# A change to a kernel

A Trainium2 kernel in raw Bass. Each change is traced through the code before it is run; then its result is given, and at the end why.

## The inputs

The reference program's inputs, by name, type and shape:

~~~text
x: float32 [16, 256, 512]
ctx_2048: float32 [16, 256, 512]
L0_attn_Wq: float32 [512, 1024]
L0_attn_Wk: float32 [512, 256]
L0_attn_Wv: float32 [512, 256]
L0_attn_Wo: float32 [1024, 512]
L0_attn_lambda_q1: float32 [32]
L0_attn_lambda_k1: float32 [32]
L0_attn_lambda_q2: float32 [32]
L0_attn_lambda_k2: float32 [32]
L0_attn_gn_w: float32 [1024]
L0_attn_gn_b: float32 [1024]
L0_xattn_QW: float32 [256, 256]
L0_xattn_Qb: float32 [256]
L0_xattn_KW: float32 [256, 256]
L0_xattn_Kb: float32 [256]
L0_xattn_VW: float32 [256, 256]
L0_xattn_Vb: float32 [256]
L0_ffn_router_w: float32 [64, 512]
L0_ffn_w1: float32 [64, 192, 512]
L0_ffn_v1: float32 [64, 192, 512]
L0_ffn_w2: float32 [64, 192, 512]
~~~

## The kernel

This version passes the check below. Parts that the changes do not touch are left out, as marked.

~~~python
import math
from contextlib import ExitStack
import numpy as np
import concourse.bass as bass
from concourse import mybir
FP32 = mybir.dt.float32
BF16 = mybir.dt.bfloat16
I32 = mybir.dt.int32
ALU = mybir.AluOpType
ACT = mybir.ActivationFunctionType
AX = mybir.AxisListType
P = 128
B, T, D = 16, 256, 512
H, KV, DH = 16, 4, 32
TT = T // P
KC = D // P
HD = 2 * DH
# ... lines 18 to 24 stand in the diff
ROW = D + EXPERTS
PAIRS = EXPERTS // 2
QUADS = PAIRS // 2
# ... lines 28 to 30 left out
SCALE = 1.0 / math.sqrt(DH)
MASKED = 1e30
STEPS = [0, 0, 10, 5, 9]
HALFWAY = [0, 0, 2, 3, 9]
SLOTS = 8
W13, W2A, W2B = 2 * KC * 2 * FF, 2 * D, D
# ... lines 37 to 46 stand in the diff
             ("wo_sb", [P, UNITS, D]), ("oT", [P, UNITS, T]),
             ("wx_sb", [P, 3, TT, T]), ("ct", [P, TT, D]), ("xn2", [P, TT, D]), ("qx", [P, 2, D])]
AT, SLAB = {}, 0
for _name, _shape in SLAB_PLAN:
    AT[_name] = SLAB
    SLAB += 4 * math.prod(_shape[1:])
SLOT_AT = [n * SLOT_BYTES for n in range(6)] + [AT["wo_sb"], AT["wx_sb"]]
assert AT["qT"] == 3 * SLOT_BYTES and AT["wo_sb"] == 6 * SLOT_BYTES and AT["wx_sb"] >= 7 * SLOT_BYTES
assert SLAB == AT["wx_sb"] + SLOT_BYTES
class Ring:
    def __init__(self, banks, names, before, lead, per, r):
        self.names, self.done, self.at = names, 0, {}
        before = dict(before)
        for n, name in enumerate(names):
            bank = banks[(lead + n) % len(banks)]
# ... lines 62 to 64 left out
    def __getitem__(self, name):
        bank, turn = self.at[name]
# ... lines 67 to 70 left out
        return self[name]
    def ended(self):
        assert self.done == len(self.names)
# ... lines 74 to 83 stand in the diff
        sums[0], sums[1] = ["gvar", "kx0", "kx1"], ["wo0", "wo1", "vx0", "route0", "route1"]
    for s in range(UNITS + 2):
        if s2 and 1 <= s <= UNITS:
# ... lines 87 to 94 stand in the diff
    def __init__(self, key, stages, used):
        self.key, self.stages, self.names = key, stages, turn_names(stages)
        self.before = [dict(u) for u in used[0]]
        self.lead = list(used[1])
        repeats = B - 3 if key == "loop" else 1
        for k, names in enumerate(self.names):
            banks = self.BANKS[k]
            assert key != "loop" or len(names) % len(banks) == 0
            for n in range(len(names)):
                bank = banks[(self.lead[k] + n) % len(banks)]
                used[0][k][bank] = used[0][k].get(bank, 0) + repeats
            used[1][k] = (self.lead[k] + repeats * len(names)) % len(banks)
    def at(self, r):
        r = r if self.key == "loop" else None
        return [Ring(self.BANKS[k], names, self.before[k], self.lead[k], len(names) // len(self.BANKS[k]), r)
                for k, names in enumerate(self.names)]
    def first(self, stage):
        return self.key == stage - 2
def all_rounds():
    used = ([{}, {}], [0, 0])
    stages = {-1: (1,), 0: (1, 2), 1: (1, 2, 3), "loop": (1, 2, 3, 4), B - 1: (2, 3, 4), B: (3, 4), B + 1: (4,)}
    return {key: Round(key, s, used) for key, s in stages.items()}
ROUNDS = all_rounds()
class Place:
    def __init__(self, nc, slab, base):
        self.nc, self.slab, self.base = nc, slab, base
# ... lines 121 to 127 stand in the diff
        stack.enter_context(nc.sbuf_tensor("slab", [P, SLAB // 4], FP32))
        place = Place(nc, SLAB, base)
        w_slot = [place.at(f"w_slot{n}", [P, WPAIR], at) for n, at in enumerate(SLOT_AT)]
        w_in = [[stack.enter_context(nc.semaphore(f"{name}_in{n}")) for n in range(SLOTS)] for name in ("w13", "w2")]
# ... lines 132 to 138 stand in the diff
    to = w_slot[k % SLOTS][:, 0:W13].rearrange("p (a n) -> p a n", a=2)
    sp.dma_start(to, wexp[k, 0:2].rearrange("a p n -> p a n")).then_inc(w_in[0][k % SLOTS], 16)
def load_output(sp, w_slot, wexp, w_in, k):
# ... lines 142 to 153 stand in the diff
    ident = tab[:, IDENT:IDENT + P]
    ident_b = sb("ident_b", [P, P], BF16)
    tri_b = sb("tri_b", [P, 2, P], BF16)
    average, spread = sb("average", [P, DH]), sb("spread", [P, P])
    gnw, gnb = sb("gnw", [P, UNITS]), sb("gnb", [P, UNITS])
    half = sb("half", [P, UNITS])
    prod, dots, lam, neglam = sb("prod", [P, 2, DH]), sb("dots", [P, 2]), sb("lam", [P, 2]), sb("neglam", [P, 1])
# ... lines 161 to 167 stand in the diff
    kx, vx = sb("kx", [P, 2, D]), sb("vx", [P, 4, T])
    pr, prT = sb("pr", [P, 4, D]), sb("prT", [P, 4, D])
    row = sb("row", [P, TT, ROW])
    rT = sb("rT", [P, KC, T])
    st6, mv, ve, rstd = sb("st6", [P, 6, 6]), sb("mv", [P, 6, 2]), sb("ve", [P, 6]), sb("rstd", [P, 6])
    low, den, rden = (sb(n, [P, 2, 8]) for n in ("low", "den", "rden"))
    cmul = sb("cmul", [P, 2, 4])
    go6, gmv = sb("go6", [P, UNITS, 6]), sb("gmv", [P, UNITS, 2])
# ... lines 176 to 180 left out
    consts_in, later_in = sem("consts_in"), sem("later_in")
    wqkv_in = [sem(f"wqkv_in{n}") for n in range(3)]
    made = sem("made")
    zeroed, spare_done = sem("zeroed"), sem("spare_done")
    lam_exp = sem("lam_exp")
    x_in, xT_in, ctx_in, x1_load = sem("x_in"), sem("xT_in"), sem("ctx_in"), sem("x1_load")
    averager = sem("averager")
    chunks_in, part_in, mean_in, centred = sem("chunks_in"), sem("part_in"), sem("mean_in"), sem("centred")
    full = {n: sem(f"bank{n}_full") for n in range(4, 8)}
# ... lines 190 to 196 stand in the diff
    gstat, gdev_in, groot, gdone = sem("gstat"), sem("gdev_in"), sem("groot"), [sem("gdone_first"), sem("gdone_later")]
    xmax, xnorm = sem("xmax"), sem("xnorm")
    row_in, rmax_in = sem("row_in"), sem("rmax_in")
    sorted_in = sem("sorted_in")
    out_done, row_done = sem("out_done"), sem("row_done")
    step = [None] + [sem(f"step{n}") for n in range(1, 5)]
    def begin(eng, ring, name):
        bank, turn = ring.next(name)
        eng.wait_ge(free[bank], turn)
        return psum[:, bank, :], full[bank]
    def filled(eng, ring, name):
        bank, turn = ring[name]
        eng.wait_ge(full[bank], turn)
        return psum[:, bank, :], free[bank]
    def emptied(eng, ring, name):
        bank, turn = ring[name]
        eng.wait_ge(free[bank], turn + 1)
    def rounds(fori, body, halves=False):
        loop = ROUNDS["loop"]
# ... lines 216 to 231 left out
    def _(sp):
        def rows_of(a, i):
            return a[bass.ds(i * T, T), :].rearrange("(t p) d -> p t d", p=P)
# ... lines 235 to 238 left out
        sp.dma_start(tab[:, :], tabs).then_inc(consts_in, 16)
        sp.dma_start(col[:, :], cols).then_inc(consts_in, 16)
        projection(1)
        sp.dma_start(xT[:, :, :], xturn[0]).then_inc(xT_in, 16)
        projection(2)
        sp.dma_start(xt[:, :, :], rows_of(x, 0)).then_inc(x_in, 16)
        for dst, src in ((wo_sb[:, :, :], wo), (wx_sb[:, :, :, :], wx), (wr_sb[:, :, :], wr)):
            sp.dma_start(dst, src).then_inc(later_in, 16)
        sp.dma_start(ct[:, :, :], rows_of(ctx, 0)).then_inc(ctx_in, 16)
# ... lines 248 to 250 left out
        def weights(n):
            load_hidden(sp, w_slot, wexp, w_in, n)
            load_output(sp, w_slot, wexp, w_in, n)
        def body(r, rd, more=True):
            turns, sums = rd.at(r)
            if 3 in rd.stages:
                b = r - 1
                if not rd.first(3):
# ... lines 259 to 261 left out
                    alone(sp)
                    bank, turn = turns["rT1"]
                    sp.wait_ge(full[bank], turn)
# ... lines 265 to 272 stand in the diff
                bank, turn = ROUNDS[B - 1].at(B - 1)[1][f"pv{UNITS - 1}"]
                sp.wait_ge(full[bank], turn)
                for n in range(3, 6):
                    weights(n)
                bank, turn = sums["wo1"]
                sp.wait_ge(full[bank], turn)
                weights(6)
                bank, turn = sums["vx1"]
                sp.wait_ge(full[bank], turn)
                weights(7)
            if 4 in rd.stages:
# ... lines 284 to 302 stand in the diff
                sp.dma_start(rows_of(out, r - 1), x1[:, :, :]).then_inc(out_done, 16)
        for r in range(-1, 2):
            body(r, ROUNDS[r])
# ... lines 306 to 310 left out
        sp.wait_ge(out_done, 16 * B)
        sp.wait_ge(row_done, 16 * B)
    @block.gpsimd
    def _(pool):
        nc.gpsimd.memset(average[:, :], 1.0 / D).then_inc(averager, 1)
        nc.gpsimd.memset(spread[:, :], 1.0 / DH).then_inc(averager, 1)
# ... lines 317 to 321 left out
        def body(r, rd, part="ab", more=True):
            turns, sums = rd.at(r)
            s1, s2, s3 = (n in rd.stages for n in (1, 2, 3))
            def root(later, b, n):
                k, per = 2 * later + n, (2 * TT if later else TT)
                pool.wait_ge(stats[later], b * per + (n + 1))
                alone(pool)
# ... lines 329 to 342 stand in the diff
                for t in range(TT):
                    for h in range(2):
                        s, k = slice(t * P, P + 2 * t * P), 4 * t + 2 * h
# ... lines 346 to 365 left out
            if s3:
                root(1, r - 1, 1)
            for s in range(2, UNITS):
# ... lines 369 to 382 stand in the diff
                nc.gpsimd.tensor_copy(v[:, :, :], v_next[:, :, :]).then_inc(v_in, 1)
        rounds(nc.gpsimd.Fori, body, halves=True)
    @block.scalar
    def _(act):
        def body(r, rd, part="ab", more=True):
            turns, sums = rd.at(r)
            s1, s2, s3, s4 = (n in rd.stages for n in (1, 2, 3, 4))
# ... lines 390 to 397 left out
                ins.then_inc(head_done[h], 1)
            def turned(j):
                for h in range(2):
# ... lines 401 to 409 stand in the diff
            def context_key(n):
                ps, freed = filled(act, sums, f"kx{n}")
                nc.scalar.activation(kx[:, n, :], ps, ACT.Identity, bias=col[:, KB + n:KB + n + 1]).then_inc(freed, 1)
            def query(n):
                ps, freed = filled(act, sums, f"qx{n}")
                nc.scalar.activation(qx[:, n, :], ps, ACT.Identity, bias=neg_qb[:, n:n + 1], scale=-1.0).then_inc(freed, 1)
            def context_weights(q):
# ... lines 417 to 419 left out
                bank, _ = sums[f"x{q}"]
                nc.scalar.activation(pr[:, q, :], psum[:, bank, :], ACT.Exp, bias=lowx[:, q:q + 1], scale=-1.0,
                                     accum_out=denx[:, q:q + 1]).then_inc(free[bank], 1)
            def route(t):
                act.wait_ge(rmax_in, (r - 2) * TT + (t + 1))
                bank, k = sums[f"route{t}"][0], 2 * TT + t
                nc.scalar.activation(pexp[:, t, :], psum[:, bank, 0:EXPERTS], ACT.Exp, bias=rnm[:, t:t + 1],
                                     scale=rstd[:, k:k + 1], accum_out=rden1[:, t:t + 1]).then_inc(free[bank], 1)
# ... lines 428 to 432 left out
            def unit(s, between=None):
                if s2 and s < UNITS:
                    exponentials(s, 1)
                if between:
                    between()
                if s2 and s + 1 < UNITS:
                    exponentials(s + 1, 0)
                if s2 and 1 <= s <= UNITS:
                    turned(s - 1)
# ... lines 442 to 444 left out
            def gap2():
                if s4:
                    act.wait_ge(sorted_in, (r - 2) * (2 * CAP // 8) + 1)
# ... lines 448 to 456 stand in the diff
                        context_weights(q)
            last = s3 and not s1 and not s2
            if "a" in part:
                if rd.key == -1:
                    for n in range(3):
                        act.wait_ge(chunks_in, n + 1)
                        nc.scalar.copy(part_sum[:, n % 2, :], psum[:, n % 2, :]).then_inc(part_in, 1)
                    act.wait_ge(made, 3)
# ... lines 465 to 468 left out
                if rd.key == 0:
                    ps, freed = filled(act, sums, "cpw")
                    nc.scalar.copy(part_sum[:, 0, 0:EXPERTS], ps[:, 0:EXPERTS]).then_inc(freed, 1)
# ... lines 472 to 481 left out
                    route(0)
                    route(1)
                unit(1)
# ... lines 485 to 491 stand in the diff
            if last:
                gap2()
# ... lines 494 to 503 stand in the diff
            if s2:
                exponentials(UNITS - 1, 1)
            if s3:
                halves(sums, "vx1", vx[:, 2:4, :])
            if s2:
                turned(UNITS - 2)
# ... lines 510 to 524 stand in the diff
        vec = nc.vector
        dve.wait_ge(consts_in, 16 * 2)
        vec.tensor_tensor(prod[:, 0, :], col[:, LAM:LAM + DH], col[:, LAM + DH:LAM + 2 * DH], ALU.mult)
        vec.tensor_tensor(prod[:, 1, :], col[:, LAM + 2 * DH:LAM + 3 * DH], col[:, LAM + 3 * DH:LAM + 4 * DH],
                          ALU.mult).then_inc(made, 1)
# ... lines 530 to 533 left out
        vec.tensor_copy(tri_b[:, :, :], tab[:, TRI:TRI + 2 * P].rearrange("p (a b) -> p a b", a=2)).then_inc(made, 1)
        dve.wait_ge(made, 2)
        vec.tensor_reduce(dots[:, :], prod[:, :, :], AX.X, ALU.add).then_inc(made, 1)
        vec.tensor_copy(keycol[:, :], tab[:, KEY0:KEY0 + TT]).then_inc(made, 1)
        def constants_later():
            dve.wait_ge(lam_exp, 1)
            vec.scalar_tensor_tensor(out=neglam[:, :], in0=lam[:, 1:2], scalar=LAMBDA_INIT, in1=lam[:, 0:1],
                                     op0=ALU.subtract, op1=ALU.subtract).then_inc(made, 1)
            dve.wait_ge(made, 5)
            dve.wait_ge(zeroed, 3)
        def body(r, rd, part="ab", more=True):
# ... lines 545 to 552 left out
            def measure(later, n, src, b):
                k = 2 * later + n
                vec.bn_stats(st6[:, k, :], src).then_inc(measured[later], 1)
                per = 2 * TT if later else TT
                dve.wait_ge(measured[later], b * per + (n + 1))
                alone(dve)
                vec.bn_aggr(mv[:, k, :], st6[:, k, :]).then_inc(stats[later], 1)
            def normalise(later, n, src, dst, b):
                k, per = 2 * later + n, (2 * TT if later else TT)
                dve.wait_ge(rooted[later], b * per + (n + 1))
                vec.tensor_scalar(dst, src, mv[:, k, 0:1], rstd[:, k:k + 1], ALU.subtract, ALU.mult).then_inc(normed[later], 1)
# ... lines 564 to 591 stand in the diff
                    at = 4 * t + 2 * h
                    ins = vec.tensor_reduce(low[:, j % 2, at:at + 2], psum[:, 2 * h:2 * h + 2, t * P:P + 2 * t * P],
                                            AX.X, ALU.min)
                ins.then_inc(head_low[h], 1)
            def reciprocals(j):
# ... lines 597 to 599 left out
                vec.tensor_scalar(cmul[:, j % 2, :], rd_[:, :, 1], neglam[:, 0:1], None, ALU.mult).then_inc(share_in, 1)
# ... lines 601 to 610 left out
            def collected(j):
                ps, freed = filled(dve, sums, f"pv{j}")
                vec.bn_stats(go6[:, j, :], ps[:, 0:T])
                vec.tensor_copy(oT[:, j, :], ps[:, 0:T]).then_inc(freed, 1)
            def unit(s):
                if s2 and s < UNITS:
                    lowest(s, 1)
                if s2 and 1 <= s <= UNITS:
                    difference(s - 1)
                if s2 and s + 1 < UNITS:
                    lowest(s + 1, 0)
                if s2 and 2 <= s < UNITS + 2:
                    collected(s - 2)
                if s2 and s < UNITS:
                    reciprocals(s)
# ... lines 626 to 673 left out
            def lowest_context(*queries):
                if s3:
                    for q in queries:
                        ps, _ = filled(dve, sums, f"x{q}")
                        vec.tensor_reduce(lowx[:, q:q + 1], ps, AX.X, ALU.min).then_inc(xmax, 1)
# ... lines 679 to 706 left out
            def first_half():
# ... lines 708 to 742 left out
                if s4:
                    for t in range(TT):
# ... lines 745 to 749 left out
                        vec.scalar_tensor_tensor(out=rnm[:, t:t + 1], in0=rmx[:, t:t + 1], scalar=-1.0, in1=rstd[:, k:k + 1],
                                                 op0=ALU.mult, op1=ALU.mult).then_inc(rmax_in, 1)
# ... lines 752 to 775 left out
            unit(2)
            if s3 and not last:
# ... lines 778 to 808 stand in the diff
            sort(*end)
            mixed(0)
# ... lines 811 to 818 left out
            unit(9)
            if s2:
# ... lines 821 to 832 stand in the diff
        rounds(nc.vector.Fori, body, halves=True)
        dve.wait_ge(sorted_in, B * (2 * CAP // 8) + 1)
    @block.tensor
    def _(pe):
        for n in range(4, 8):
            pe.sem_inc(free[n], 1)
        def mm(out_, lhsT, rhs, start, stop):
            return nc.tensor.matmul(out_, lhsT, rhs, start=start, stop=stop)
        def body(r, rd):
            turns, sums = rd.at(r)
            s1, s2, s3, s4 = (n in rd.stages for n in (1, 2, 3, 4))
            def turn(name, pieces):
                ps, done = begin(pe, turns, name)
                for n, piece in enumerate(pieces):
                    ins = nc.tensor.transpose(ps[:, n * P:(n + 1) * P], piece, ident)
                ins.then_inc(done, 1)
            def product(name, groups, n=BANK):
                ps, done = begin(pe, sums, name)
                for g, pairs in enumerate(groups):
                    for k, (lhsT, rhs) in enumerate(pairs):
                        ins = mm(ps[:, g * n:(g + 1) * n], lhsT, rhs, k == 0, k == len(pairs) - 1)
                ins.then_inc(done, 1)
            def scores(pairs):
# ... lines 856 to 862 left out
                for t in range(TT):
                    for j, q in maps:
# ... lines 865 to 867 left out
                        if t == 1:
                            ins.then_inc(head_full[q // 2], 1)
# ... lines 870 to 873 left out
            def weigh(j):
# ... lines 875 to 878 left out
                ps, done = begin(pe, sums, f"pv{j}")
                for k in range(TT):
                    for h in range(2):
                        g = 2 * (j // 4) + h
                        ins = nc.tensor.matmul(ps[h * HD:(h + 1) * HD, k * P:T], v[:, k, g * HD:(g + 1) * HD],
                                               diffT[:, j % 2, h, k * T:k * T + T - k * P], start=(k == 0), stop=(k == 1),
                                               skip_group_check=True)
# ... lines 886 to 899 stand in the diff
            def turn_weights(q):
                pe.wait_ge(xnorm, (r - 1) * 4 + (q + 1))
# ... lines 902 to 909 stand in the diff
                ps, done = begin(pe, sums, f"x{q}")
                mm(ps, qx[:, 0, q * P:(q + 1) * P], kx[:, 0, :], True, False)
                mm(ps, qx[:, 1, q * P:(q + 1) * P], kx[:, 1, :], False, True).then_inc(done, 1)
            heads = tab[:, HEADS:HEADS + P]
            def chunk_sums(n):
                pe.wait_ge(wqkv_in[n], 16)
                if n >= 2:
                    pe.wait_ge(part_in, n - 1)
                for c in range(KC):
                    ins = nc.tensor.matmul(psum[c * DH:(c + 1) * DH, n % 2, :], average[:, :], wqkv_sb[:, c, n * BANK:(n + 1) * BANK],
                                           start=True, stop=True, skip_group_check=True)
                ins.then_inc(chunks_in, 1)
            def means(n):
                pe.wait_ge(part_in, n + 1)
                if n >= 2:
                    pe.wait_ge(centred, n - 1)
                mm(psum[:, 2 + n % 2, :], spread[:, :], part_sum[:, n % 2, :], True, True).then_inc(mean_in, 1)
            def visit(s):
# ... lines 928 to 933 stand in the diff
                    weigh(j)
            def late(s):
                if s2 and 1 <= s <= UNITS:
                    turn_difference(s - 1)
            def turn_result():
                for t in range(TT):
                    pe.wait_ge(measured[1], (r - 2) * (2 * TT) + (TT + t + 1))
# ... lines 941 to 991 left out
            def turn_keys():
                pe.wait_ge(row_in, r - 1)
                ps, done = begin(pe, turns, "keyT")
# ... lines 995 to 997 left out
                ins.then_inc(done, 1)
            visit(2)
            collect(0)
            if s4 and not last:
# ... lines 1002 to 1015 stand in the diff
                for n in range(2):
                    product(f"qx{n}", [[(wx_sb[:, 0, t, n * P:(n + 1) * P], xn2[:, t, :]) for t in range(TT)]])
            if last:
                turn_keys()
# ... lines 1020 to 1026 stand in the diff
                    emptied(pe, sums, name)
                context_scores(0)
                context_scores(1)
# ... lines 1030 to 1044 stand in the diff
                turn_weights(0)
                turn_weights(1)
            collect(5)
            if s3:
                context_v(1)
            late(7)
            if s3:
# ... lines 1052 to 1064 stand in the diff
                emptied(pe, sums, "vx0")
                emptied(pe, sums, "vx1")
# ... lines 1067 to 1086 stand in the diff
                ring.ended()
        rounds(nc.tensor.Fori, body)
    block_context.__exit__(None, None, None)
def experts(nc, st, psum, wexp, out, table, toks, found, tab, w_slot, w_in):
    def sb(name, shape, dt=FP32):
        return st.enter_context(nc.sbuf_tensor(name, shape, dt))
    def sem(name):
        return st.enter_context(nc.semaphore(name))
# ... lines 1095 to 1376 left out
def constants():
    tabs = np.zeros((P, TAB), np.float32)
    tabs[:, IDENT:IDENT + P] = np.eye(P)
    tri = np.where(np.arange(P)[None, :] > np.arange(P)[:, None] % HD, MASKED, 0.0)
    tabs[:, TRI:TRI + 2 * P] = np.tile(tri, (1, 2))
# ... lines 1382 to 1394 stand in the diff
    tabs[1:EXPERTS:2, SPARE:SPARE + CAP] += P
    for n in range(2):
        tabs[:, SPCOL + n] = TOKENS + n * P + np.arange(P)
    return tabs
def chunks(w):
    return np.ascontiguousarray(w.reshape(-1, P, w.shape[-1]).transpose(1, 0, 2))
def kernel(x, ctx_2048, L0_attn_Wq, L0_attn_Wk, L0_attn_Wv, L0_attn_Wo, L0_attn_lambda_q1, L0_attn_lambda_k1,
# ... lines 1402 to 1405 left out
    heads = np.array([[4 * (2 * (j // 4) + h) + j % 4 for h in range(2)] for j in range(UNITS)]).reshape(-1)
    pairs = np.concatenate([np.arange(0, DH, 2), np.arange(1, DH, 2)])
    inner = np.concatenate([i * DH + pairs for i in range(2)])
    q_cols = (heads[:, None] * HD + inner[None, :]).reshape(-1)
    k_cols = (np.arange(KV)[:, None] * HD + inner[None, :]).reshape(-1)
# ... lines 1411 to 1415 left out
    cols = np.concatenate([columns(a["L0_attn_gn_w"][o_rows]), columns(a["L0_attn_gn_b"][o_rows]),
# ... lines 1417 to 1423 left out
    wexp = np.concatenate([w13.reshape(PAIRS, P, W13), w2a.reshape(PAIRS, P, W2A), w2b.reshape(PAIRS, P, W2B)], axis=2)
    wexp = wexp.reshape(PAIRS, P, 3, THIRD).transpose(0, 2, 1, 3)
    arrays = {
# ... lines 1427 to 1433 stand in the diff
        "cols": cols,
        "tabs": constants(),
        "wexp": wexp,
    }
    arrays = {k: np.ascontiguousarray(v) for k, v in arrays.items()}
    nc = bacc.Bacc("TRN2", target_bir_lowering=False, num_devices=1)
    args = [nc.dram_tensor(k, v.shape, FP32, kind="ExternalInput").ap() for k, v in arrays.items()]
# ... lines 1441 to 1446 stand in the diff
~~~

## The check

Each version is built for the chip and then run in the instruction-level simulator with its race detector on. The run must end, and the outputs must be finite and agree with the reference within bounds. A version can fail by a data race, a semaphore race, a deadlock, NaN or inf, wrong values, a read of memory that it has not written, or a refusal by the build. The simulator fills memory that was never written with NaN and refuses most reads of bytes that still belong to an earlier tile. The race detector takes semaphore waits and drains, with what follows from them, as order. Queue order serves between TensorE's matmuls and transposes, except in the row-tile case below; on another engine it does not order a compute instruction's write after an earlier compute instruction's read, whatever the distance. It also counts as data races, when nothing orders them, two engines on one PSUM bank and 32-partition quadrant, reads included; two matmuls from different row tiles of one tiling mode into one bank and quadrant; and two Pool instructions in which different Q7 cores both read or both write the same 16 partitions, the cores being counted from each operand's start partition. A wait on an engine's compute instruction covers its earlier compute instructions. Most reads of SBUF or PSUM bytes last written under another tensor's name are refused, padding included.

## Change 1, to the kernel above

~~~diff
--- before.py
+++ after.py
@@ -18,7 +18,8 @@
 UNITS = H // 2
 NQK = 2 * H * DH + 2 * KV * DH
 NQKV = NQK + KV * HD
-ROPE_PARTS = [(0, 512), (512, 512), (1024, 256)]
+BLOCKS = 5
+OTHER = [d ^ DH // 2 for d in range(DH)]
 BANK = 512
 EXPERTS, TOPK, FF, CAP = 64, 8, 192, 64
 TOKENS = B * T
@@ -37,10 +38,10 @@
 WPAIR = W13 + W2A + W2B
 THIRD = WPAIR // 3
 SLOT_BYTES = WPAIR * 4
-IDENT, TRI, HEADS, COS, SIN, KEY0, SPARE, SPCOL, TAB = 0, 128, 384, 512, 640, 768, 770, 834, 836
+IDENT, TRI, HEADS, COS, SIN, KEY0, SPARE, SPCOL, TAB = 0, 128, 384, 512, 768, 1024, 1026, 1090, 1092
 GW, GB, QB, KB, VB, LAM, COLS = 0, 8, 16, 18, 20, 22, 150
 SLAB_PLAN = [("wqkv_sb", [P, KC, NQKV]), ("xt", [P, TT, D]), ("part", [P, 2, BANK]), ("xT", [P, KC, T]),
-             ("rope1", [P, 2, BANK]), ("rope2", [P, 2, BANK]), ("qk", [P, TT, NQK]),
+             ("rope1", [P, 2, 2, T]), ("rope2", [P, 2, 2, T]), ("rope_k", [P, 2, 2, T]), ("rbc", [P, T]), ("cosr", [P, T]), ("sinr", [P, T]), ("gap", [P, 768]),
              ("qT", [P, UNITS, T]), ("kT", [P, 2, T]), ("ex", [P, 2, 4, 3 * P]), ("diff", [P, 2, 2, 3 * P]),
              ("diffT", [P, 2, 2, 3 * P]), ("spare", [P, 2048]), ("v", [P, TT, KV * HD]), ("v_next", [P, TT, KV * HD]),
              ("pad", [P, 2048]),
@@ -74,10 +75,10 @@
 def turn_names(stages):
     s1, s2, s3, s4 = (n in stages for n in (1, 2, 3, 4))
     last = s3 and not s1 and not s2
-    turns = [["rT0", "rT1"] * s4, [], ["keyT"] * s4, [], [], [], [], ["pT0", "pT1"] * s3, [], ["qT3"] * s1]
-    sums = [["gvar", "kx0", "kx1", "vx0"] * s3, ["route0", "route1"] * s4 + ["wo0", "wo1"] * s3, ["qa0", "qb0"] * s1,
-            ["kv0"] * s1 + ["qx0", "qx1"] * s3, ["qa1"] * s1 + ["x0", "x1"] * s3, ["qb1"] * s1 + ["x2", "x3"] * s3,
-            ["kv1"] * s1, ["vx1"] * s3, ["h0"] * s3, ["gmean"] * s2 + ["h1"] * s3]
+    turns = [["rT0", "rT1"] * s4, [], ["keyT"] * s4, [], [], [], [], ["pT0", "pT1"] * s3, [], ["gmean"] * s2]
+    sums = [["gvar", "kx0", "kx1", "vx0"] * s3, ["route0", "route1"] * s4 + ["wo0", "wo1"] * s3, ["v0", "rp4"] * s1,
+            ["rp0"] * s1 + ["qx0", "qx1"] * s3, ["rp1"] * s1 + ["x0", "x1"] * s3, ["rp2"] * s1 + ["x2"] * s3,
+            ["v1"] * s1 + ["x3"] * s3, ["vx1"] * s3, ["h0"] * s3, ["rp3"] * s1 + ["h1"] * s3]
     if stages == (1, 2):
         sums[0] = ["cpw", "cmw"]
     if last:
@@ -87,8 +88,7 @@
             turns[s] += [f"dT{s - 1}{h}" for h in range(2)]
         if s2 and 2 <= s:
             sums[s] = [f"pv{s - 2}"] + sums[s]
-    turns[UNITS - 1] += ["pT2", "pT3"] * s3 + ["kT", "qT0"] * s1
-    turns[UNITS] += ["qT1", "qT2"] * s1
+    turns[UNITS - 1] += ["pT2", "pT3"] * s3
     return sum(turns, []), sum(sums, [])
 class Round:
     BANKS = ([4, 5], [6, 7])
@@ -121,7 +121,7 @@
     def at(self, name, shape, offset):
         assert offset + 4 * math.prod(shape[1:]) <= self.slab, name
         return self.nc.alloc_sbuf_tensor_at(name, shape, FP32, offset=self.base + offset)
-def build(nc, x, xturn, ctx, wqkv, wo, wx, wr, cols, tabs, wexp, out, table, toks):
+def build(nc, x, xturn, ctx, wqkv, wo, wx, wr, cols, tabs, wexp, out, table, toks, factors):
     with ExitStack() as stack:
         psum = stack.enter_context(nc.psum_tensor("psum", [P, 8, BANK], FP32))
         base = (nc.sbuf_base + 31) // 32 * 32
@@ -132,7 +132,7 @@
         found = stack.enter_context(nc.sbuf_tensor("found", [EXPERTS, CAP], FP32))
         tab = stack.enter_context(nc.sbuf_tensor("tab", [P, TAB], FP32))
         with ExitStack() as st:
-            attention(nc, st, psum, place, x, xturn, ctx, wqkv, wo, wx, wr, cols, tabs, wexp, out, table, found, tab, w_slot, w_in)
+            attention(nc, st, psum, place, x, xturn, ctx, wqkv, wo, wx, wr, cols, tabs, wexp, out, table, factors, found, tab, w_slot, w_in)
         with ExitStack() as st:
             experts(nc, st, psum, wexp, out, table, toks, found, tab, w_slot, w_in)
 def load_hidden(sp, w_slot, wexp, w_in, k):
@@ -142,12 +142,12 @@
     sp.dma_start(w_slot[k % SLOTS][:, W13:WPAIR], wexp[k, 2]).then_inc(w_in[1][k % SLOTS], 16)
 def alone(eng):
     eng.nop(nofuse=True)
-def attention(nc, st, psum, place, x, xturn, ctx, wqkv, wo, wx, wr, cols, tabs, wexp, out, table, found, tab, w_slot, w_in):
+def attention(nc, st, psum, place, x, xturn, ctx, wqkv, wo, wx, wr, cols, tabs, wexp, out, table, factors, found, tab, w_slot, w_in):
     def sb(name, shape, dt=FP32):
         return st.enter_context(nc.sbuf_tensor(name, shape, dt))
     def sem(name):
         return st.enter_context(nc.semaphore(name))
-    slab = {name: place.at(name, shape, AT[name]) for name, shape in SLAB_PLAN if name not in ("pad", "spare")}
+    slab = {name: place.at(name, shape, AT[name]) for name, shape in SLAB_PLAN if name not in ("pad", "spare", "gap")}
     wqkv_sb, wo_sb, wx_sb = slab["wqkv_sb"], slab["wo_sb"], slab["wx_sb"]
     wr_sb = sb("wr_sb", [P, KC, EXPERTS])
     col = sb("col", [P, COLS])
@@ -161,7 +161,8 @@
     keycol, neg_qb = sb("keycol", [P, TT]), sb("neg_qb", [P, 2])
     keys = sb("keys", [EXPERTS, CAP + T])
     xt, ct, xn2, xT, part_sum = (slab[n] for n in ("xt", "ct", "xn2", "xT", "part"))
-    rope1, rope2, qk, qT, kT = (slab[n] for n in ("rope1", "rope2", "qk", "qT", "kT"))
+    rope1, rope2, rope_k, qT, kT = (slab[n] for n in ("rope1", "rope2", "rope_k", "qT", "kT"))
+    rbc, cosr, sinr = (slab[n] for n in ("rbc", "cosr", "sinr"))
     v, v_next, ex, diff, diffT = (slab[n] for n in ("v", "v_next", "ex", "diff", "diffT"))
     oT, qx = slab["oT"], slab["qx"]
     x1 = sb("x1", [P, TT, D])
@@ -190,7 +191,9 @@
     free = {n: sem(f"bank{n}_free") for n in range(4, 8)}
     measured, stats, ve_in, rooted, normed = ([sem(f"{n}_{m}") for m in ("first", "later")]
                                               for n in ("measured", "stats", "ve_in", "rooted", "normed"))
-    k_roped, rope_sum = sem("k_roped"), sem("rope_sum")
+    rope_sum, tabled = sem("rope_sum"), sem("tabled")
+    factors_out, factors_in = sem("factors_out"), sem("factors_in")
+    sine_in, k_shuffled = sem("sine_in"), sem("k_shuffled")
     v_in = sem("v_in")
     head_full, head_low, head_done = ([sem(f"head{h}_{n}") for h in range(2)] for n in ("full", "low", "done"))
     share_in, shared, diff_in = sem("share_in"), sem("shared"), sem("diff_in")
@@ -265,8 +268,7 @@
                     alone(sp)
                 sp.dma_start(x1[:, :, :], rows_of(x, b)).then_inc(x1_load, 16)
             if rd.key == B - 1:
-                bank, turn = ROUNDS["loop"].at(B - 2)[0]["qT3"]
-                sp.wait_ge(full[bank], turn)
+                sp.wait_ge(rope_sum, BLOCKS * B)
                 for n in range(3):
                     weights(n)
             if rd.key == B:
@@ -284,19 +286,28 @@
                 sp.wait_ge(row_in, r - 1)
                 alone(sp)
                 sp.dma_start(rows_of(table, r - 2), row[:, :, :]).then_inc(row_done, 16)
-            if 1 in rd.stages and more:
-                sp.wait_ge(measured[0], TT * (r + 2))
+            if 1 in rd.stages:
+                sp.wait_ge(rooted[0], TT * (r + 2))
                 alone(sp)
-                sp.dma_start(xt[:, :, :], rows_of(x, r + 2)).then_inc(x_in, 16)
-                bank, turn = sums["kv1"]
-                sp.wait_ge(full[bank], turn)
+                if rd.key != -1:
+                    sp.wait_ge(tabled, r + 1)
+                    alone(sp)
+                sp.dma_start(factors[0, :].rearrange("(t p) -> p t", p=P), rstd[:, 0:TT]).then_inc(factors_out, 16)
+                sp.wait_ge(factors_out, 16 * (r + 2))
                 alone(sp)
-                sp.dma_start(xT[:, :, :], xturn[bass.ds(r + 2, 1), :, :, :].rearrange("o p c t -> (o p) c t")).then_inc(xT_in, 16)
+                sp.dma_start(rbc[:, :], factors.broadcast_to([P, T])).then_inc(factors_in, 16)
+                if more:
+                    sp.dma_start(xt[:, :, :], rows_of(x, r + 2)).then_inc(x_in, 16)
             if 3 in rd.stages and 2 in rd.stages:
                 bank, turn = sums["vx1"]
                 sp.wait_ge(full[bank], turn)
                 alone(sp)
                 sp.dma_start(ct[:, :, :], rows_of(ctx, r)).then_inc(ctx_in, 16)
+            if 1 in rd.stages and more:
+                bank, turn = sums["rp3"]
+                sp.wait_ge(full[bank], turn)
+                alone(sp)
+                sp.dma_start(xT[:, :, :], xturn[bass.ds(r + 2, 1), :, :, :].rearrange("o p c t -> (o p) c t")).then_inc(xT_in, 16)
             if 3 in rd.stages:
                 emptied(sp, sums, "h1")
                 alone(sp)
@@ -329,14 +340,25 @@
                 nc.gpsimd.tensor_scalar(ve[:, k:k + 1], mv[:, k, 1:2], EPS, None, ALU.add).then_inc(ve_in[later], 1)
                 pool.wait_ge(ve_in[later], b * per + (n + 1))
                 nc.gpsimd.tensor_tensor(rstd[:, k:k + 1], ve[:, k:k + 1], half[:, 0:1], ALU.pow).then_inc(rooted[later], 1)
-            def rope(k):
-                lo, n = ROPE_PARTS[k % 3]
-                if k % 3 < 2:
-                    emptied(pool, sums, ("qa", "qb")[k % 3] + str(k // 3))
+            def rope(m):
+                emptied(pool, sums, f"rp{m}")
+                alone(pool)
+                if m < 4:
+                    a, b, to = rope1[:, m % 2, :, :], rope2[:, m % 2, :, :], qT[:, 2 * m:2 * m + 2, :]
+                    nc.gpsimd.tensor_tensor(b, b, sinr[:, :].unsqueeze(1).broadcast_to([P, 2, T]), ALU.mult).then_inc(sine_in, 1)
+                    pool.wait_ge(sine_in, (r + 1) * 4 + (m + 1))
+                    alone(pool)
                 else:
-                    pool.wait_ge(k_roped, (r + 1) * TT + (k // 3 + 1))
-                nc.gpsimd.tensor_tensor(qk[:, k // 3, lo:lo + n], rope1[:, k % 2, 0:n], rope2[:, k % 2, 0:n],
-                                        ALU.add).then_inc(rope_sum, 1)
+                    a, b, to = rope_k[:, 0, :, :], rope_k[:, 1, :, :], kT[:, :, :]
+                if s2:
+                    pool.wait_ge(head_full[1], (r * UNITS + (2 * m + 2 if m < 4 else UNITS)) * 2)
+                    alone(pool)
+                nc.gpsimd.tensor_tensor(to, a, b, ALU.add).then_inc(rope_sum, 1)
+            def tables():
+                pool.wait_ge(factors_in, 16 * (r + 2))
+                alone(pool)
+                nc.gpsimd.tensor_tensor(cosr[:, :], tab[:, COS:COS + T], rbc[:, :], ALU.mult)
+                nc.gpsimd.tensor_tensor(sinr[:, :], tab[:, SIN:SIN + T], rbc[:, :], ALU.mult).then_inc(tabled, 1)
             def shares(j):
                 pool.wait_ge(share_in, r * UNITS + (j + 1))
                 alone(pool)
@@ -369,14 +391,19 @@
                 if s2:
                     shares(s)
                 if s1:
-                    for k in {2: [0, 1], 3: [2], 4: [3], 5: [4], 6: [5]}.get(s, []):
+                    if s == 2:
+                        tables()
+                    for k in {3: [0], 4: [1], 5: [2], 6: [4]}.get(s, []):
                         rope(k)
             if s3:
                 root(1, r - 1, 2)
+            if s1:
+                rope(3)
+            if s3:
                 root(1, r - 1, 3)
             if s1:
-                emptied(pool, sums, "kv0")
-                emptied(pool, sums, "kv1")
+                emptied(pool, sums, "v0")
+                emptied(pool, sums, "v1")
                 if s2:
                     filled(pool, sums, f"pv{UNITS - 1}")
                 alone(pool)
@@ -401,9 +428,9 @@
                     ps, freed = filled(act, turns, f"dT{j}{h}")
                     nc.scalar.copy(diffT[:, j % 2, h, :], ps[:, 0:3 * P]).then_inc(freed, 1)
             def value(t):
-                ps, freed = filled(act, sums, f"kv{t}")
-                act.wait_ge(k_roped, (r + 1) * TT + (t + 1))
-                nc.scalar.activation(v_next[:, t, :], ps[:, 256:512], ACT.Identity, scale=rstd[:, t:t + 1]).then_inc(freed, 1)
+                ps, freed = filled(act, sums, f"v{t}")
+                act.wait_ge(rooted[0], (r + 1) * TT + (t + 1))
+                nc.scalar.activation(v_next[:, t, :], ps[:, 0:KV * HD], ACT.Identity, scale=rstd[:, t:t + 1]).then_inc(freed, 1)
             def halves(ring, name, dst):
                 ps, freed = filled(act, ring, name)
                 nc.scalar.copy(dst, ps.rearrange("p (a b) -> p a b", a=dst.shape[1])).then_inc(freed, 1)
@@ -448,9 +475,6 @@
                     ps, freed = filled(act, turns, "keyT")
                     alone(act)
                     nc.scalar.copy(keys[:, CAP:CAP + T], ps[0:EXPERTS, 0:T]).then_inc(freed, 1)
-            def gap3():
-                if s1:
-                    value(0)
             def weights(*queries):
                 if s3:
                     for q in queries:
@@ -485,7 +509,9 @@
             if "b" not in part:
                 return
             unit(2, None if last else gap2)
-            unit(3, gap3)
+            if s1:
+                value(0)
+            unit(3)
             if s3:
                 query(0)
                 query(1)
@@ -494,10 +520,11 @@
             unit(4)
             weights(0, 1)
             unit(5)
-            weights(2, 3)
+            weights(2)
             unit(6)
             if s1:
                 value(1)
+            weights(3)
             if s3:
                 for q in range(2):
                     halves(turns, f"pT{q}", prT[:, :, q * P:(q + 1) * P])
@@ -510,15 +537,9 @@
             if s3:
                 for q in range(2, 4):
                     halves(turns, f"pT{q}", prT[:, :, q * P:(q + 1) * P])
-            if s1:
-                halves(turns, "kT", kT[:, :, :])
-                halves(turns, "qT0", qT[:, 0:2, :])
             unit(UNITS)
             if s1:
-                halves(turns, "qT1", qT[:, 2:4, :])
                 exponentials(UNITS, 0)
-                halves(turns, "qT2", qT[:, 4:6, :])
-                halves(turns, "qT3", qT[:, 6:8, :])
         rounds(nc.scalar.Fori, body, halves=True)
     @block.vector
     def _(dve):
@@ -564,28 +585,31 @@
             def halves(ring, name, dst):
                 ps, freed = filled(dve, ring, name)
                 vec.tensor_copy(dst, ps.rearrange("p (a b) -> p a b", a=dst.shape[1])).then_inc(freed, 1)
-            def rope(k):
-                t, part = divmod(k, 3)
-                ps, freed = filled(dve, sums, ("qa", "qb", "kv")[part] + str(t))
-                if k >= 2:
-                    dve.wait_ge(rope_sum, (r + 1) * (3 * TT) + (k - 1))
-                n = ROPE_PARTS[part][1]
-                g, h = n // DH, DH // 2
-                src = ps[:, 0:n].rearrange("p (g d) -> p g d", d=DH)
-                a = rope1[:, k % 2, 0:n].rearrange("p (g d) -> p g d", d=DH)
-                b = rope2[:, k % 2, 0:n].rearrange("p (g d) -> p g d", d=DH)
-                at = (2 * (part == 2) + t) * DH
-                cos, sin = tab[:, COS + at:COS + at + DH], tab[:, SIN + at:SIN + at + DH]
-                dve.wait_ge(rooted[0], (r + 1) * TT + (t + 1))
+            def rope(m):
+                if m == 4:
+                    dve.wait_ge(tabled, r + 2)
+                    alone(dve)
+                    if rd.key != -1:
+                        dve.wait_ge(rope_sum, (r + 1) * BLOCKS)
+                        alone(dve)
+                elif m >= 2:
+                    dve.wait_ge(rope_sum, (r + 1) * BLOCKS + (m - 1))
+                    alone(dve)
+                ps, freed = filled(dve, sums, f"rp{m}")
                 alone(dve)
-                scale = rstd[:, t:t + 1]
-                vec.scalar_tensor_tensor(out=b[:, :, 0:h], in0=src[:, :, h:DH], scalar=scale, op0=ALU.mult, op1=ALU.mult,
-                                         in1=sin[:, 0:h].unsqueeze(1).broadcast_to([P, g, h]))
-                vec.scalar_tensor_tensor(out=b[:, :, h:DH], in0=src[:, :, 0:h], scalar=scale, op0=ALU.mult, op1=ALU.mult,
-                                         in1=sin[:, h:DH].unsqueeze(1).broadcast_to([P, g, h]))
-                ins = vec.scalar_tensor_tensor(out=a, in0=src, scalar=scale, op0=ALU.mult, op1=ALU.mult,
-                                               in1=cos.unsqueeze(1).broadcast_to([P, g, DH]))
-                ins.then_inc(freed if part < 2 else k_roped, 1)
+                src, cos = ps.rearrange("p (u t) -> p u t", u=2), cosr[:, :].unsqueeze(1).broadcast_to([P, 2, T])
+                if m == 4:
+                    sin = sinr[:, :].unsqueeze(1).broadcast_to([P, 2, T])
+                    vec.stream_shuffle(rope1[:, 0, :, :], src, OTHER)
+                    vec.scalar_tensor_tensor(out=rope_k[:, 0, :, :], in0=src, scalar=-SCALE, op0=ALU.mult, op1=ALU.mult,
+                                             in1=cos).then_inc(k_shuffled, 1)
+                    dve.wait_ge(k_shuffled, r + 2)
+                    alone(dve)
+                    vec.scalar_tensor_tensor(out=rope_k[:, 1, :, :], in0=rope1[:, 0, :, :], scalar=-SCALE, op0=ALU.mult,
+                                             op1=ALU.mult, in1=sin).then_inc(freed, 1)
+                else:
+                    vec.stream_shuffle(rope2[:, m % 2, :, :], src, OTHER)
+                    vec.tensor_tensor(rope1[:, m % 2, :, :], src, cos, ALU.mult).then_inc(freed, 1)
             def lowest(j, h):
                 dve.wait_ge(head_full[h], (r * UNITS + (j + 1)) * 2)
                 for t in range(TT):
@@ -778,31 +802,29 @@
                 for t in range(TT):
                     normalise(1, t, x1[:, t, :], xn2[:, t, :], r - 1)
             if s1:
+                rope(4)
+            unit(3)
+            if s1:
                 rope(0)
-                rope(1)
-            unit(3)
-            if s1:
-                rope(2)
             sort(*early)
             unit(4)
             if s1:
-                rope(3)
+                rope(1)
             sort(*fourth)
             lowest_context(0, 1)
             unit(5)
             if s1:
-                rope(4)
+                rope(2)
             sort(*middle)
-            lowest_context(2, 3)
+            lowest_context(2)
             if last:
                 normal_weights(0)
             unit(6)
+            lowest_context(3)
             if s3 and not last:
                 normal_weights(0)
             if s3:
                 normal_weights(1)
-            if s1:
-                rope(5)
             unit(7)
             sort(*late)
             unit(8)
@@ -821,12 +843,14 @@
                 emptied(dve, sums, f"pv{UNITS - 1}")
                 alone(dve)
                 vec.bn_aggr(gmv[:, UNITS - 1, :], go6[:, UNITS - 1, :]).then_inc(gstat, 1)
-                ps, freed = filled(dve, sums, "gmean")
+                ps, freed = filled(dve, turns, "gmean")
                 vec.tensor_copy(gm[:, :], ps[:, 0:UNITS]).then_inc(freed, 1)
-                emptied(dve, sums, "gmean")
+                emptied(dve, turns, "gmean")
                 after(2, vec.tensor_tensor(gdev[:, :], gmv[:, :, 0], gm[:, :], ALU.subtract))
                 after(2, vec.tensor_tensor(gsq[:, :], gdev[:, :], gdev[:, :], ALU.mult))
                 vec.tensor_tensor(gdev[:, :], gsq[:, :], gmv[:, :, 1], ALU.add).then_inc(gdev_in, 1)
+            if s1:
+                rope(3)
             mixed(1)
             for n in rd.stages:
                 assert steps[n] == STEPS[n], (n, steps)
@@ -886,14 +910,15 @@
                 ins.then_inc(done, 1)
             def output(t):
                 product(f"wo{t}", [[(oT[:, j, t * P:(t + 1) * P], wo_sb[:, j, :]) for j in range(UNITS)]])
-            def qkv(t, part):
-                if rd.first(1) and t == 0:
-                    if part < 2:
-                        chunk_sums(part + 1)
-                        means(part + 1)
-                    pe.wait_ge(centred, part + 1)
-                product(("qa", "qb", "kv")[part] + str(t),
-                        [[(xT[:, c, t * P:(t + 1) * P], wqkv_sb[:, c, part * BANK:(part + 1) * BANK]) for c in range(KC)]])
+            def centred_by(n):
+                if rd.first(1):
+                    pe.wait_ge(centred, n)
+            def value(t):
+                product(f"v{t}", [[(xT[:, c, t * P:(t + 1) * P], wqkv_sb[:, c, 0:KV * HD]) for c in range(KC)]], KV * HD)
+            def rotary(b):
+                at = (KV * HD if b == 4 else BANK + 2 * P * b)
+                product(f"rp{b}", [[(wqkv_sb[:, c, at + u * P:at + (u + 1) * P], xT[:, c, :]) for c in range(KC)]
+                                   for u in range(2)], T)
             def context_v(n):
                 product(f"vx{n}", [[(ct[:, t, lt * P:(lt + 1) * P], wx_sb[:, 2, t, :]) for t in range(TT)]
                                    for lt in (2 * n, 2 * n + 1)], T)
@@ -902,8 +927,6 @@
                 turn(f"pT{q}", [pr[:, q, k * P:(k + 1) * P] for k in range(4)])
             def mixed(n):
                 product(f"h{n}", [[(vx[:, k, n * P:(n + 1) * P], prT[:, k, :]) for k in range(4)]])
-            def turn_queries(n):
-                turn(f"qT{n}", [qk[:, t, j * P:(j + 1) * P] for j in (2 * n, 2 * n + 1) for t in range(TT)])
             def context_k(n):
                 product(f"kx{n}", [[(wx_sb[:, 1, t, n * P:(n + 1) * P], ct[:, t, :]) for t in range(TT)]])
             def context_scores(q):
@@ -928,6 +951,9 @@
                 if s2:
                     pe.wait_ge(head_done[0], r * UNITS + (s + 1))
                     alone(pe)
+                    if s == 5:
+                        pe.wait_ge(rope_sum, (r + 1) * BLOCKS)
+                        alone(pe)
                     scores([(s, 1), (s + 1, 0)] if s + 1 < UNITS else [(s, 1)])
             def collect(j):
                 if s2:
@@ -1002,14 +1028,23 @@
                 turn_keys()
             if s1:
                 pe.wait_ge(xT_in, (r + 2) * 16)
-                qkv(0, 0)
+                alone(pe)
+                if rd.first(1):
+                    chunk_sums(1)
+                    means(1)
+                centred_by(1)
+                value(0)
             late(2)
             if s1:
-                qkv(0, 1)
+                if rd.first(1):
+                    chunk_sums(2)
+                    means(2)
+                rotary(4)
             visit(3)
             collect(1)
             if s1:
-                qkv(0, 2)
+                centred_by(2)
+                rotary(0)
             late(3)
             if s3:
                 pe.wait_ge(normed[1], (r - 1) * (2 * TT) + TT)
@@ -1020,7 +1055,7 @@
             visit(4)
             collect(2)
             if s1:
-                qkv(1, 0)
+                rotary(1)
             late(4)
             if s3:
                 for name in ("qx0", "qx1"):
@@ -1030,15 +1065,17 @@
             visit(5)
             collect(3)
             if s1:
-                qkv(1, 1)
+                centred_by(3)
+                rotary(2)
             late(5)
             if s3:
                 context_scores(2)
-                context_scores(3)
             visit(6)
             collect(4)
             if s1:
-                qkv(1, 2)
+                value(1)
+            if s3:
+                context_scores(3)
             late(6)
             visit(7)
             if s3:
@@ -1052,13 +1089,6 @@
                 turn_weights(2)
                 turn_weights(3)
             collect(6)
-            if s1:
-                if rd.key == -1:
-                    pe.wait_ge(consts_in, 16 * 2)
-                    pe.wait_ge(made, 2)
-                pe.wait_ge(rope_sum, (r + 2) * (3 * TT))
-                turn("kT", [qk[:, t, (UNITS + g) * P:(UNITS + g + 1) * P] for g in range(2) for t in range(TT)])
-                turn_queries(0)
             if s3:
                 emptied(pe, turns, "pT2")
                 emptied(pe, turns, "pT3")
@@ -1067,20 +1097,23 @@
                 mixed(0)
             late(8)
             if s1:
-                emptied(pe, turns, "kT")
-                emptied(pe, turns, "qT0")
+                if rd.key == -1:
+                    pe.wait_ge(consts_in, 16 * 2)
+                    pe.wait_ge(made, 2)
+                pe.wait_ge(rope_sum, (r + 1) * BLOCKS + 4)
+                alone(pe)
                 if s2:
                     pe.wait_ge(head_done[0], r * UNITS + UNITS)
                     alone(pe)
                 scores([(0, 0)])
-                turn_queries(1)
             collect(7)
             if s1:
-                turn_queries(2)
-                turn_queries(3)
+                rotary(3)
             if s2:
                 pe.wait_ge(gstat, r + 1)
-                product("gmean", [[(heads, gmv[:, :, 0])]], UNITS)
+                alone(pe)
+                ps, done = begin(pe, turns, "gmean")
+                mm(ps[:, 0:UNITS], heads, gmv[:, :, 0], True, True).then_inc(done, 1)
             if s3:
                 mixed(1)
             for ring in (turns, sums):
@@ -1382,13 +1415,9 @@
     tabs[:, HEADS:HEADS + P] = np.kron(np.eye(P // HD), np.full((HD, HD), 1.0 / HD))
     inv = (1.0 / np.float32(10000.0) ** (np.arange(0, DH, 2, dtype=np.float32) / np.float32(DH))).astype(np.float32)
     angle = (np.arange(T, dtype=np.float32)[:, None] * inv[None, :]).astype(np.float32).astype(np.float64)
+    tabs[:, COS:COS + T] = np.tile(np.cos(angle).T, (2 * P // DH, 1))
+    tabs[:, SIN:SIN + T] = np.tile(np.concatenate([-np.sin(angle).T, np.sin(angle).T]), (P // DH, 1))
     for t in range(TT):
-        a = angle[t * P:(t + 1) * P]
-        cos, sin = np.concatenate([np.cos(a), np.cos(a)], 1), np.concatenate([-np.sin(a), np.sin(a)], 1)
-        for n, by in enumerate((1.0, -SCALE)):
-            at = (n * TT + t) * DH
-            tabs[:, COS + at:COS + at + DH] = by * cos
-            tabs[:, SIN + at:SIN + at + DH] = by * sin
         tabs[:, KEY0 + t] = TOKENS - B * (t * P + np.arange(P))
     tabs[:, SPARE:SPARE + CAP] = TOKENS + np.arange(CAP)
     tabs[PAIRS:EXPERTS, SPARE:SPARE + CAP] += CAP
@@ -1427,7 +1456,7 @@
         "x": np.asarray(x).reshape(TOKENS, D),
         "xturn": np.asarray(x).reshape(B, T, KC, P).transpose(0, 3, 2, 1),
         "ctx": np.asarray(ctx_2048).reshape(TOKENS, D),
-        "wqkv": chunks(np.concatenate([a["L0_attn_Wq"][:, q_cols], a["L0_attn_Wk"][:, k_cols], a["L0_attn_Wv"]], 1)),
+        "wqkv": chunks(np.concatenate([a["L0_attn_Wv"], a["L0_attn_Wk"][:, k_cols], a["L0_attn_Wq"][:, q_cols]], 1)),
         "wo": chunks(a["L0_attn_Wo"][o_rows]),
         "wx": np.stack([chunks(a[f"L0_xattn_{n}W"].T) for n in "QKV"], 1),
         "wr": chunks(a["L0_ffn_router_w"].T),
@@ -1441,6 +1470,7 @@
     out = nc.dram_tensor("out", (TOKENS + SPARES, D), FP32, kind="ExternalOutput").ap()
     table = nc.dram_tensor("table", (TOKENS, ROW), FP32, kind="Internal").ap()
     toks = nc.dram_tensor("toks", (2, PAIRS * CAP), FP32, kind="Internal").ap()
-    build(nc, *args, out, table, toks)
+    factors = nc.dram_tensor("factors", (1, T), FP32, kind="Internal").ap()
+    build(nc, *args, out, table, toks, factors)
     r = run_bass_kernel_spmd(nc, [arrays], core_ids=[0])
     return r.results[0]["out"][:TOKENS].reshape(B, T, D)
~~~

### Trace

1. Hunks in order.
- Constants: `ROPE_PARTS` gives way to `BLOCKS = 5` and `OTHER`. TAB grows from 836 to 1092.
- Slab plan: `qk` goes. `rope_k`, `rbc`, `cosr`, `sinr` and `gap` come, and rope1/rope2 are reshaped.
- `turn_names`: the kT/qT turns go, gmean moves to the turns, and v0, v1 and rp0 to rp4 come.
- `build`/`attention`: `factors` in DRAM; semaphores tabled, factors_out, factors_in, sine_in, k_shuffled.
- SP: the weights of slots 0 to 2 wait on rope_sum; rstd goes out to factors and back into rbc; xT is loaded after rp3.
- Pool: `rope(m)` writes qT/kT directly, and `tables()` is new.
- ScalarE: values from v0/v1, no q/k copies, and weights(3) moved.
- VectorE: `rope(m)` uses `stream_shuffle`, in order 4, 0, 1, 2, 3.
- PE: `rotary`, new call order, new waits.
- Host: tables laid out by d × t, wqkv columns ordered V, K, Q.

2. Slab bytes. wqkv_sb is 24576, xt ends at 28672, part at 32768, xT at 36864, rope1 at 40960, rope2 at 45056, rope_k at 49152. Then rbc ends at 50176, cosr at 51200, sinr at 52224, and gap adds 3072 to reach 55296 = 3·18432. The qT assert holds. tab grows by 1 KiB per partition; the full SBUF total cannot be formed here.

3. Ring parity and order. Loop turns: 16 dT + rT 2 + keyT 1 + pT 4 + gmean 1 = 24. Loop sums: 4+4+2+3+3+2+2+1+1+2 plus 8 pv = 32. Both are even. PE issues pv0, v0, rp4, pv1, rp0, qx0, qx1, pv2, rp1, x0, x1, pv3, rp2, x2, pv4, v1, x3, pv5, vx1, pv6, h0, pv7, rp3, h1, which is the list's order. For turns, dT7 comes before gmean in both.

4. Does SP overwrite slots 0 to 2 too early? It waits for `rope_sum` at `BLOCKS * B`. Stage 1 runs in B rounds with five increments each, the last being Pool's rope(3). That one waited on `emptied(rp3)`, hence on VectorE's last read of cosr and PE's last read of xT and wqkv_sb. rbc's last read is in tables(), earlier on Pool and covered by its later completion. This is ordered.

5. factors and rbc. SP waits rooted[0] at 2(r+2), then `tabled` at r+1 (previous rbc read over), writes factors, waits 16(r+2), and reads them back. The Trainium skill's DMA page asks for exactly that full-count wait between dependent DMAs. Pool waits `factors_in` at 16(r+2) before tables(), so its next root write to rstd follows the DMA's read. In tables(), cosr is read by VectorE only after `tabled` at r+2. The rewrite of cosr next round follows `emptied(rp3)` on Pool, and Pool's own sinr read ended with sine_in.

6. Do qT/kT get overwritten while scores still read them? Pool's rope(0) at s=3 waits head_full[1] ≥ (8r+2)·2, which is unit 1; rope(1) waits for unit 3, rope(2) for unit 5, rope(4) and rope(3) for unit 7. Readers: `scores([(0, 0)])` waits rope_sum at 5(r+1)+4, and Pool's order 0, 1, 2, 4 makes the fourth kT's. Units 6 and 7 need rope(3); visit(5) waits 5(r+1), which is the previous round's total. Both sides are ordered.

7. Can Pool's rope(4) at s=6 deadlock? It waits for visit(7). PE reaches visit(7) after v1 (needs x2 freed by weights(2)), x3 (needs pv4 freed in VectorE unit(6)) and late(6), which needs difference 5. None needs shares(7). VectorE unit(7) needs shares(6), issued before rope(4). VectorE's rope(2) needs rope_sum +1, from Pool s=3. No cycle shows.

8. Values. `d ^ DH // 2` parses as d ^ 16, the partner half. The sine rows are −sin then +sin, and K gets −SCALE once per product. V sits at column 0, K at 256 and Q at 512, matching `at`. `stream_shuffle` has a PSUM fp32 source and an SBUF destination; the VectorE page gives STREAM_SHUFFLE a rate for PSUM operands.

9. Scratch reuse on VectorE. Writers of rope1[:, 0]: rope(4)'s shuffle, rope(0)'s tensor_tensor, rope(2)'s. rope(2) waits rope_sum at 5(r+1)+1, meaning rope(0) was summed, and rope(3) waits +2. rope(4) waits the previous round's total. What about rope(0) after rope(4)? rope(4) ends with
`vec.scalar_tensor_tensor(out=rope_k[:, 1, :, :], in0=rope1[:, 0, :, :], ...).then_inc(freed, 1)`,
a read of rope1[:, 0]. rope(0) later issues
`vec.tensor_tensor(rope1[:, m % 2, :, :], src, cos, ALU.mult)`.
For m = 0 neither the `m == 4` nor the `m >= 2` branch runs. The only wait is `filled(dve, sums, "rp0")`. The k_shuffled wait precedes the reading instruction and does not cover it.

10. Does the rp0 wait bring the order indirectly? In the loop rp4 is index 10 and rp0 index 12, one bank, so `begin` of rp0 on PE waits rp4's freed increment. The read therefore precedes PE, and PE precedes the write. Round 0: cpw, cmw, pv0, v0, rp4, pv1, rp0 give indices 4 and 6, again one bank.

11. Round −1 has stages (1,). Its sums are v0, rp4, rp0, rp1, rp2, v1, rp3 with lead 0, on banks 6, 7, 6, 7, 6, 7, 6. rp4 has bank 7 and rp0 bank 6. `begin(rp0)` waits free[6], which v0's ScalarE copy increments. That copy waits for v0 full and rooted[0] only, with no link to rp4. PE's other wait there is `centred_by(2)`. The lines incrementing centred are left out, but no centring stands between rope(4) and rope(0): only unit(3) does, and its printed blocks are all guarded by s2, false here. PE waits on nothing from rope(4)'s last instruction.

12. So in round −1 the read of rope1[:, 0] and the write by rope(0) have only the VectorE queue between them. The check does not take that as order for a write after an earlier read. `alone` is a nop, not a drain. Intervening work is just rope(0)'s shuffle, which carries no increment. rope2[:, 0] is not touched by rope(4), and rope_k is guarded by the rope_sum wait in later rounds.

13. Weighing: the layout, rings, DRAM round trip, qT/kT reuse and arithmetic close. The one open place is the first prologue round, where bank parity no longer supplies the order that later rounds get from it. It is independent of timing, being a missing edge. The forecast is a data race on rope1[:, 0] in SBUF between rope(4)'s last multiply and rope(0)'s multiply on VectorE; the residual doubt lies in left-out lines.

Verdict before the run: it fails with a data race (chance of passing: 16 in 100).

### Result

The version was refused by the build.

~~~text
ValueError: Your last dimension for factors ap.ap=[[1, 128], [128, 2]] isn't contiguous! This results in O(n) DMAs for 1 element each. Fix or silence with `dma_start(..., allow_slow_non_contiguous=True)` or `with nc.allow_non_contiguous_dma(reason=...)`, which add [1, 1] padding
  line 135, in build: attention(nc, st, psum, place, x, xturn, ctx, wqkv, wo, wx, wr, cols, tabs, wexp, out, table, factors, found, tab, w_slot, w_in)
  line 234, in attention: @block.sync
  line 316, in _: body(r, ROUNDS[r])
  line 295, in body: sp.dma_start(factors[0, :].rearrange("(t p) -> p t", p=P), rstd[:, 0:TT]).then_inc(factors_out, 16)
~~~

## Trying a fix

The build refuses the store from `rstd[:, 0:TT]` to `factors`. Its rearrange `(t p) -> p t` gives the printed pattern [[1, 128], [128, 2]]: both values of one partition lie 128 elements apart, so the last dimension is not contiguous. The change's new store line set this off. A repair must keep each pair adjacent in DRAM, `(p t)`. Reordering on the load would only move the stride to the `rbc` DMA, so `rbc` keeps the pair order and `tables()` reads it through an on-chip view in token order. Steps 9 to 12 also found an open write after read on `rope1[:, 0]`, hidden by this refusal; `rope(0)` gets a wait for the release of rp4, which `rope(4)`'s last multiply signals. No other printed new DMA has a strided last dimension.

~~~diff
--- before.py
+++ after.py
@@ -293,5 +293,5 @@
                     sp.wait_ge(tabled, r + 1)
                     alone(sp)
-                sp.dma_start(factors[0, :].rearrange("(t p) -> p t", p=P), rstd[:, 0:TT]).then_inc(factors_out, 16)
+                sp.dma_start(factors[0, :].rearrange("(p t) -> p t", p=P), rstd[:, 0:TT]).then_inc(factors_out, 16)
                 sp.wait_ge(factors_out, 16 * (r + 2))
                 alone(sp)
@@ -358,6 +358,9 @@
                 pool.wait_ge(factors_in, 16 * (r + 2))
                 alone(pool)
-                nc.gpsimd.tensor_tensor(cosr[:, :], tab[:, COS:COS + T], rbc[:, :], ALU.mult)
-                nc.gpsimd.tensor_tensor(sinr[:, :], tab[:, SIN:SIN + T], rbc[:, :], ALU.mult).then_inc(tabled, 1)
+                by = rbc[:, :].rearrange("q (p t) -> q t p", t=TT)
+                for dst, at in ((cosr, COS), (sinr, SIN)):
+                    ins = nc.gpsimd.tensor_tensor(dst[:, :].rearrange("q (t p) -> q t p", t=TT),
+                                                  tab[:, at:at + T].rearrange("q (t p) -> q t p", t=TT), by, ALU.mult)
+                ins.then_inc(tabled, 1)
             def shares(j):
                 pool.wait_ge(share_in, r * UNITS + (j + 1))
@@ -596,4 +599,6 @@
                     dve.wait_ge(rope_sum, (r + 1) * BLOCKS + (m - 1))
                     alone(dve)
+                elif m == 0:
+                    emptied(dve, sums, "rp4")
                 ps, freed = filled(dve, sums, f"rp{m}")
                 alone(dve)
~~~

The store's pattern becomes [[2, 128], [1, 2]] and the broadcast load stays unit step. Token t·128 + p is read from rbc at 2p + t, so the tables keep their values. The new wait counts an increment that VectorE has already issued, so it cannot deadlock, and it closes the missing edge of the first prologue round. Risks are the untried `stream_shuffle` operands, the DRAM broadcast and faults hidden behind left-out lines. Chance of passing: 57 in 100.

The patched version passed the check.

The run confirms that the build accepts the `(p t)` store and that the outputs stay within bounds; the patched version was not run on a chip. The patch cures the refusal and gives up no part of the change. Keeping each pair adjacent in DRAM is not the only way past the refusal, as the try has it: the message also offers to allow the strided pattern. The rp4 wait was not tested alone, and the suspicion rests partly on left-out lines, those that increment `centred` among them, so the race is not proven; in the loop, where the two share a bank, it adds no order. `emptied(pe, sums, "rp4")` before `rotary(0)` would order it too.

## Why change 1 failed

The deciding rule is a check of the builder, known from its message: in a raw Bass kernel like this one, a DMA's strided last dimension is refused unless the kernel explicitly allows it. The Trainium skill's DMA page gives the cost behind it, one descriptor per element. Before the change `rstd` never left SBUF on its way to the rotary step: `rope(k)` took `rstd[:, t:t + 1]` as its per-partition scalar, so no DRAM view of it existed.

On a chip. The build refuses this version, so no program exists and nothing reaches a chip.

The trace in hindsight. Step 5 fell short. What it says about order is right, but it followed the factors round trip for order only ("writes factors, waits 16(r+2), and reads them back") and never wrote out the access pattern of the new DRAM operand. Step 1 had already listed the DMA as new. Step 13 then went wrong: it counted the DRAM round trip among the parts that close and called the prologue round the one open place, so the verdict named a data race where the build refused the store.

Steps 9 to 13 named a race on `rope1[:, 0, :, :]` between rope(4)'s last multiply and rope(0)'s multiply in round -1. The failing version never reached the detector, so that claim was not tested. The patched version closes the edge with a wait. Its pass fits the suspicion but does not prove it.

Steps 3 and 4 hold.

To carry over. When a change adds a DMA through a rearranged DRAM view, write out its [step, count] pairs and look at the last one before tracing its semaphores; where the last step is not 1, either choose a DRAM layout that makes it 1 and let an engine's on-chip view restore the order, or allow the strided pattern explicitly and accept its descriptors.
